# A change to a kernel

A Trainium2 kernel in raw Bass. Each change is traced through the code before it is run; then its result is given, and at the end why.

## The inputs

The reference program's inputs, by name, type and shape:

~~~text
x: float32 [1250, 1024]
src: int32 [20000]
dst: int32 [20000]
L0_gnn_rms_w: float32 [1024]
L0_gnn_W_down: float32 [1024, 256]
L0_gnn_Wl: float32 [256, 256]
L0_gnn_Wr: float32 [256, 256]
L0_gnn_att: float32 [4, 64]
L0_gnn_W_up: float32 [256, 1024]
L0_ffn_w_gate: float32 [352, 1024]
L0_ffn_w_up: float32 [352, 1024]
L0_ffn_w_down: float32 [1024, 352]
~~~

## The kernel

This version passes the check below. Parts that the changes do not touch are left out, as marked.

~~~python
from contextlib import ExitStack
import concourse.bass as bass
from concourse import mybir
N, IN, HID, H, D = 1250, 1024, 256, 4, 64
E, INTER, FP4 = 20000, 352, 16
P = 128
NB = 10
BN = N // NB
TILES = -(-E // P)
STEPS = TILES + NB - 1
PAIRS = STEPS // 2
PADDED = STEPS + 6
KC = IN // P
CH = 2 * BN
CHUNKS = N // CH
W2 = 2 * HID
D1 = D + 1
ROW = H * D1
GU = 2 * INTER
NQ = IN // FP4
NQH = INTER // FP4
EXT = 2 * H + 1
EXT_AT = HID // 16
WORD = 4
BIG = 1e30
FAR = 5000.0
RING = 4
UP_BANKS = ((3, 4), (5, 6))
DOWN_BANKS = (0, 3)
FIRST_BLOCKS = NB - 2
SPLIT = 112
QCOLS = (P, P, INTER - 2 * P)
MAGIC = 1.5 * 2.0 ** 22
class Chain:
    def __init__(self, engine, semaphore):
        self.engine, self.semaphore, self.base, self.k = engine, semaphore, 0, 0
    def mark(self, instruction):
        instruction.then_inc(self.semaphore, 1)
        self.k += 1
    def settle(self):
        self.engine.wait_ge(self.semaphore, self.base + self.k)
    def link(self, instruction):
        self.mark(instruction)
        self.settle()
    def enter(self, index, each):
        self.before, self.each = self.base + self.k, each
        self.base, self.k = self.before + index * each, 0
    def leave(self, times):
        assert self.k == self.each, self.k
        self.base, self.k = self.before + times * self.each, 0
def gnn_ffn(nc, x, xT, src, dst, rms, w_down, w_lr, att, w_up, f_gu, f_down, out, xl_table, gu_table, dn_table):
    fp32, i32 = mybir.dt.float32, mybir.dt.int32
    ALU, ACT, AX = mybir.AluOpType, mybir.ActivationFunctionType, mybir.AxisListType
    ctx = ExitStack()
    with ctx:
        def sb(name, shape, dt=fp32):
            return ctx.enter_context(nc.sbuf_tensor(name, shape, dt))
        def sem(name):
            return ctx.enter_context(nc.semaphore(name))
        arena = sb("arena", [P, STEPS * ROW])
        gathered = arena[:, :].rearrange("p (s f) -> p s f", f=ROW)
        class Cursor:
            def __init__(self, at=0):
                self.at = at
            def take(self, *shape, parts=P):
                size = 1
                for n in shape:
                    size *= n
                view = arena[0:parts, self.at:self.at + size]
                self.at += size
                assert self.at <= STEPS * ROW
                if len(shape) == 1:
                    return view
                names = "abcd"[:len(shape)]
                return view.rearrange(f"p ({' '.join(names)}) -> p {' '.join(names)}",
                                      **{c: n for c, n in zip(names[1:], shape[1:])})
# ... lines 77 to 84 left out
        centred = c0.take(2, W2, parts=BN)
        self_sum = c0.take(2 * H, D, parts=BN)
        weighed_l = c0.take(2 * H, D, parts=BN)
        self_pos = c0.take(2 * H, parts=BN)
        xl_sb = c0.take(NB, ROW, parts=BN)
        count_i = c0.take(STEPS).bitcast(i32)
        slide_i = c0.take(P + 3).bitcast(i32)
        QUANTISER_AT = STEPS * ROW - 5 * IN - KC * P
# ... lines 93 to 101 left out
        xl_back = c1.take(NB, ROW, parts=BN)
# ... lines 103 to 106 left out
        BACK_STEPS = -(-c1.at // ROW)
# ... lines 108 to 123 left out
        xr_all = sb("xr_all", [P, 3 * H * 256 + 3 * 256])
        xr_sb = xr_all[0:BN, 0:NB * ROW].rearrange("p (b f) -> p b f", b=NB)
# ... lines 126 to 132 left out
        ident = slide[:, 1:P + 1]
        att_row = sb("att_row", [P, HID])
# ... lines 135 to 137 left out
        target_column = sb("target_column", [1, STEPS], i32)
# ... lines 139 to 141 left out
        msg = sb("msg", [P, 2, 2 * ROW])
        scratch = sb("scratch", [P, 4 * HID])
        onehotT = sb("onehotT", [BN, 2, 2, P])
# ... lines 145 to 159 left out
        psum = ctx.enter_context(nc.psum_tensor("psum", [P, 8, 512], fp32))
        bank = [psum[:, n, :] for n in range(8)]
# ... lines 162 to 197 left out
        var_ready, power_ready, h_ready, h_copied, lr_ready, centred_ready, rows_done = (
            sem(n) for n in ("var_ready", "power_ready", "h_ready", "h_copied", "lr_ready", "centred_ready",
                             "rows_done"))
# ... lines 201 to 203 left out
        q_exact_in, q_exact = sem("q_exact_in"), sem("q_exact")
        gathered_in = [sem(f"gathered_in{r}") for r in range(RING)]
        weighed = sem("weighed")
        onehot_ready, onehotT_ready, onehotT_copied, xr_ready, msg_added, act_ready, att_done = (
            sem(n) for n in ("onehot_ready", "onehotT_ready", "onehotT_copied", "xr_ready", "msg_added",
                             "act_ready", "att_done"))
        seg_turned, seg_copied = sem("seg_turned"), sem("seg_copied")
        pairs_ready, pairs_copied, ends_ready, ends_turned, runs_ready, runs_turned, max_ready, max_turned = (
            sem(n) for n in ("pairs_ready", "pairs_copied", "ends_ready", "ends_turned",
# ... lines 213 to 226 left out
        def in_bytes(view):
            return view.bitcast(mybir.dt.uint8)
        def row_at(base, offset, size):
            return in_bytes(base)[:, bass.ds(offset, size * WORD)].bitcast(fp32)
        sums_all = psum[0:BN, 0:5, :].rearrange("p a b -> p (a b)")
        rel_all, score_all, ext_all = rel[:, :], score[:, :, :].rearrange("p s h -> p (s h)"), xr_all[:, 0:STEPS * EXT]
        def group_at(base, i, g, words):
            return row_at(base, g * words * WORD if i is None else i * (4 * words * WORD) + g * words * WORD, words)
        def per_head(slot):
            return msg[:, slot, :].rearrange("p (a e) -> p a e", e=D1)
        block = ctx.enter_context(nc.Block())
        DOWN, FULL, TAIL = range(3)
        TAIL_ROWS = GU % P
        DOWN_TILES, FULL_TILES = IN // (2 * P), GU // P
# ... lines 241 to 247 left out
        WQ_STORES = 1 + 2 * DOWN_TILES + FULL_TILES
        def is_first(kind, n):
            return kind == DOWN and isinstance(n, int) and n == 0
        def load_weights(sp, kind, n):
            if kind == DOWN:
                sp.dma_start(q_in[:, 0:2 * INTER].rearrange("p (j i) -> p j i", j=2),
                             f_down[bass.ds(n * 2 * P, 2 * P), :].rearrange("(j p) i -> p j i", j=2)).then_inc(wq_in, 16)
            else:
                first = FULL_TILES * P if kind == TAIL else n * P
                rows = rows_in[kind]
                sp.dma_start(q_in[0:rows, :], f_gu[bass.ds(first, rows), :]).then_inc(wq_in, 16)
# ... lines 259 to 290 left out
            def next_weights(kind, n, after_kind, after):
                sp.wait_ge(q_exact_in, order[after_kind](after) + 1)
                load_weights(sp, kind, n)
                store_quantised(sp, after_kind, after)
# ... lines 295 to 345 left out
        def _(act):
            def exact_below(kind, n):
                rows, width = rows_in[kind], width_of[kind]
                act.wait_ge(q_exact_in, order[kind](n) + 1)
                nc.scalar.activation(q_w[0:rows, 0:width], q_v[0:rows, 0:width], ACT.Copy,
                                     scale=1.0 - 2.0 ** -24).then_inc(q_exact, 1)
            def weights_out(kind, n):
                if not is_first(kind, n):
                    act.wait_ge(wq_stored, stored_before[kind](n))
                for half in range(2):
                    act.wait_ge(wq_turned, 2 * order[kind](n) + half + 1)
                    columns = bank[6 + half][:, :].rearrange("p (c n) -> p c n", c=4)
                    if kind != DOWN:
                        rows = rows_in[kind]
                        nc.scalar.activation(q_turned[:, 4 * half:4 * half + 4, 0:rows], columns[:, :, 0:rows],
                                             ACT.Copy).then_inc(wq_copied, 1)
                    elif half == 0:
                        nc.scalar.activation(q_turned[:, 0:4, :], columns, ACT.Copy).then_inc(wq_copied, 1)
                    else:
                        nc.scalar.activation(q_turned[0:QCOLS[2], 4:6, :], columns[0:QCOLS[2], 0:2, :],
                                             ACT.Copy).then_inc(wq_copied, 1)
            act.wait_ge(seg_turned, 1)
            nc.scalar.activation(seg_pair, bank[2][0:PAIRS, 0:2 * P], ACT.Copy).then_inc(seg_copied, 1)
            exact_below(DOWN, 0)
            act.wait_ge(c_ready, 1)
            nc.scalar.activation(cT, bank[4][:, 0:2].unsqueeze(2).broadcast_to([P, 2, BN]), ACT.Copy).then_inc(c_copied, 1)
            act.wait_ge(cw_ready, 1)
            nc.scalar.activation(cW, bank[5][0:BN, :], ACT.Copy).then_inc(cw_copied, 1)
            weights_out(DOWN, 0)
            with act.Fori(0, CHUNKS) as c:
                for half in range(2):
                    act.wait_ge(h_ready, 2 * c + half + 1)
                    nc.scalar.activation(hT[:, half, :], bank[half][:, 0:CH], ACT.Copy).then_inc(h_copied, 1)
                exact_below(FULL, c)
                weights_out(FULL, c)
            def onehots_out(g, slot):
                nc.scalar.activation(onehotT[:, slot, :, :],
                                     bank[slot][0:BN, 0:2 * P].rearrange("p (u e) -> p u e", u=2),
                                     ACT.Copy).then_inc(onehotT_copied, 1)
            act.wait_ge(onehotT_ready, 1)
            onehots_out(0, 0)
            act.wait_ge(onehotT_ready, 2)
            onehots_out(1, 1)
            with act.Fori(0, DOWN_TILES - 1) as i:
                exact_below(DOWN, i + 1)
                weights_out(DOWN, i + 1)
            exact_below(TAIL, 0)
            weights_out(TAIL, 0)
            def leaky(g, slot):
                act.wait_ge(msg_added, g + 1)
                m = per_head(slot)[:, :, 0:D]
                nc.scalar.activation(m, m, ACT.Relu, scale=0.8).then_inc(act_ready, 1)
            leaky(0, 0)
            act.wait_ge(onehotT_ready, 3)
            act.wait_ge(xr_ready, 1)
            onehots_out(2, 0)
            leaky(1, 1)
            with act.Fori(0, (PAIRS - 3) // 2) as i:
                for u in range(2):
                    g, slot = 2 * i + 2 + u, u
                    act.wait_ge(onehotT_ready, g + 2)
                    act.wait_ge(xr_ready, g)
                    onehots_out(g + 1, 1 - slot)
                    leaky(g, slot)
            leaky(PAIRS - 1, 0)
            for n in range(2):
                act.wait_ge(pairs_ready, n + 1)
                nc.scalar.activation(m_e[:, 2 * n:2 * n + 2, :], bank[n][0:PAIRS, :].rearrange("p (h e) -> p h e", h=2),
                                     ACT.Copy).then_inc(pairs_copied, 1)
            act.wait_ge(exp_in, 1)
            nc.scalar.activation(extras[:, :, 0:H], score[:, :, :], ACT.Exp).then_inc(exp_done, 1)
            nc.scalar.activation(extras[:, :, H:2 * H], extras[:, :, H:2 * H], ACT.Exp, scale=-1.0).then_inc(exp_done, 1)
            def attended_out(b, slot):
                act.wait_ge(attended_turned, b + 1)
                if not isinstance(b, int):
                    act.wait_ge(up_ready, 2 * b - 2)
                nc.scalar.activation(attendedT[:, slot, :, :],
                                     bank[(0, 7)[slot]][:, 0:2 * BN].rearrange("p (c n) -> p c n", c=2),
                                     ACT.Copy).then_inc(attended_copied, 1)
            attended_out(0, 0)
            attended_out(1, 1)
# ... lines 427 to 429 left out
            def normalise(b):
                nc.scalar.activation(f_y, x1[:, bass.ds(b, 1), :].rearrange("p a f -> p (a f)"), ACT.Identity,
                                     bias=shift[:, bass.ds(b, 1)], scale=r_y[:, bass.ds(b, 1)]).then_inc(normed, 1)
            def below_x(b):
                act.wait_ge(x_rounding_in, b + 1)
                nc.scalar.activation(f_w, f_v, ACT.Copy, scale=1.0 - 2.0 ** -24).then_inc(x_exact, 1)
            def xqT_out(b):
                for half in range(2):
                    act.wait_ge(xq_turned, 2 * b + half + 1)
                    nc.scalar.activation(xqT[:, 4 * half:4 * half + 4, :],
                                         bank[1 + half][:, 0:4 * BN].rearrange("p (c n) -> p c n", c=4),
                                         ACT.Copy).then_inc(xq_copied, 1)
            def gate_silu(b):
                act.wait_ge(gu_ready, b + 1)
                nc.scalar.activation(h_s, bank[5][0:BN, 0:INTER], ACT.Silu).then_inc(gate_read, 1)
            def below_h(b):
                act.wait_ge(h_rounding_in, b + 1)
                nc.scalar.activation(h_w, h_v, ACT.Copy, scale=1.0 - 2.0 ** -24).then_inc(h_exact, 1)
            def hqT_out(b):
                act.wait_ge(hq_turned, b + 1)
                nc.scalar.activation(hqT[:, 0:2, :], bank[7][:, 0:2 * BN].rearrange("p (c n) -> p c n", c=2),
                                     ACT.Copy).then_inc(hq_copied, 1)
                nc.scalar.activation(hqT[0:QCOLS[2], 2, :], bank[7][0:QCOLS[2], 2 * BN:3 * BN],
                                     ACT.Copy).then_inc(hq_copied, 1)
            act.wait_ge(norm_in, 1)
            normalise(0)
# ... lines 456 to 484 left out
        def _(dve):
# ... lines 486 to 535 left out
                def b3(a):
                    return a.rearrange("p (g e) -> p g e", e=FP4)
                def per_block(a):
                    return a[0:n, 0:blocks].unsqueeze(2).broadcast_to([n, blocks, FP4])
# ... lines 540 to 551 left out
            Q_LINKS = 8
            def quantise_weights(kind, n):
                rows, width, number = rows_in[kind], width_of[kind], order[kind](n)
                dve.wait_ge(wq_in, 16 * number + 16)
                if not is_first(kind, n):
                    dve.wait_ge(wq_turned, 2 * number)
                quantise(*(a[0:rows, 0:width] for a in (q_in, q_v, q_w, q_m, q_out)), rows, width, q_exact_in, q_exact,
                         number + 1).then_inc(wq_ready, 1)
# ... lines 560 to 595 left out
            link(nc.vector.tensor_tensor(r_y[:, :], r_y[:, :], r_t[:, :], ALU.mult))
            dve.wait_ge(cw_copied, 1)
            dve.wait_ge(att_in, 16)
            with dve.Fori(0, CHUNKS) as c:
                own.enter(c, 10 + Q_LINKS)
                quantise_weights(FULL, c)
                for u in range(2):
                    dve.wait_ge(lr_ready, 2 * c + u + 1)
# ... lines 604 to 606 left out
                for u in range(2):
                    block_u = bass.ds(2 * c + u, 1)
                    for rows, first in ((xl_sb, 0), (xr_sb, HID)):
                        mark(nc.vector.tensor_scalar(
                            rows[:, block_u, :].rearrange("p a (h e) -> p (a h) e", e=D1)[:, :, 0:D],
                            centred[:, u, first:first + HID].rearrange("p (h d) -> p h d", h=H),
                            r_y[:, block_u], None, ALU.mult))
                settle()
                two = bass.ds(2 * c, 2)
                xl_two = xl_sb[:, two, :].rearrange("p u (h e) -> p (u h) e", e=D1)
                xr_two = xr_sb[:, two, :].rearrange("p u (h e) -> p (u h) e", e=D1)
                att_two = att_row[0:BN, :].rearrange("p (h d) -> p h d", h=H).unsqueeze(1).broadcast_to([BN, 2, H, D])
                def split(a):
                    return a.rearrange("p (u h) d -> p u h d", u=2)
                mark(nc.vector.scalar_tensor_tensor(split(weighed_l), split(xl_two[:, :, 0:D]), 0.2, att_two, ALU.mult, ALU.mult))
                link(nc.vector.tensor_tensor(self_sum, xl_two[:, :, 0:D], xr_two[:, :, 0:D], ALU.add))
                mark(nc.vector.tensor_reduce(xl_two[:, :, D], weighed_l, AX.X, ALU.add))
                link(nc.vector.tensor_scalar(self_sum, self_sum, 0.8, 0.0, ALU.mult, ALU.max))
                link(nc.vector.tensor_tensor(split(self_sum), split(self_sum), att_two, ALU.mult))
                link(nc.vector.tensor_reduce(self_pos, self_sum, AX.X, ALU.add))
                nc.vector.scalar_tensor_tensor(xr_two[:, :, D], self_pos, -1.0, xl_two[:, :, D], ALU.mult,
                                               ALU.subtract).then_inc(rows_done, 1)
                dve.wait_ge(rows_done, c + 1)
            own.leave(CHUNKS)
            def onehots(i, g):
                nc.vector.tensor_tensor(onehot[:, g % 4, :, :], count_row[:, 0:BN].unsqueeze(1).broadcast_to([P, 2, BN]),
                                        group_at(rel_all, i, g, 2).unsqueeze(2).broadcast_to([P, 2, BN]),
                                        ALU.is_equal).then_inc(onehot_ready, 1)
            for g in range(4):
                onehots(None, g)
            with dve.Fori(0, DOWN_TILES - 1) as i:
                own.enter(i, Q_LINKS)
                quantise_weights(DOWN, i + 1)
            own.leave(DOWN_TILES - 1)
            quantise_weights(TAIL, 0)
            def add_source(i, g):
                slot, before = g % 2, 0 if i is None else 4 * i
                for u in range(2):
                    dve.wait_ge(gathered_in[(2 * slot + u) % RING], 16 * (g // 2 + 1) if i is None else 32 * i + 16 * (g // 2 + 1))
                dve.wait_ge(xr_ready, before + g + 1)
                nc.vector.tensor_tensor(msg[:, slot, :].rearrange("p (u f) -> p u f", u=2),
                                        psum[:, 2 + 2 * slot:4 + 2 * slot, 0:ROW],
                                        group_at(arena[:, :], i, g, 2 * ROW).rearrange("p (u f) -> p u f", u=2),
                                        ALU.add).then_inc(msg_added, 1)
            def weigh(i, g):
                slot, before = g % 2, 0 if i is None else 4 * i
                dve.wait_ge(act_ready, before + g + 1)
                m = per_head(slot)[:, :, 0:D].rearrange("p (u h) d -> p u h d", u=2)
                nc.vector.tensor_tensor(m, m, att_row[:, :].rearrange("p (h d) -> p h d", h=H).unsqueeze(1).broadcast_to(
                    [P, 2, H, D]), ALU.mult).then_inc(weighed, 1)
            def sum_score(i, g):
                dve.wait_ge(weighed, (0 if i is None else 4 * i) + g + 1)
                nc.vector.tensor_reduce(group_at(score_all, i, g, 2 * H), per_head(g % 2), AX.X, ALU.add).then_inc(att_done, 1)
            add_source(None, 0)
            weigh(None, 0)
            add_source(None, 1)
            sum_score(None, 0)
            dve.wait_ge(onehotT_ready, 1)
            onehots(None, 4)
            with dve.Fori(0, (PAIRS - 3) // 4) as i:
                for g in (2, 3, 4, 5):
                    weigh(i, g - 1)
                    dve.wait_ge(att_done, 4 * i + g - 1)
                    add_source(i, g)
                    sum_score(i, g - 1)
                    dve.wait_ge(onehotT_ready, 4 * i + g)
                    onehots(i, g + 3)
            weigh(None, PAIRS - 2)
            dve.wait_ge(att_done, PAIRS - 2)
            add_source(None, PAIRS - 1)
            sum_score(None, PAIRS - 2)
            weigh(None, PAIRS - 1)
            sum_score(None, PAIRS - 1)
            dve.wait_ge(pairs_copied, 2)
            for h in range(H):
# ... lines 682 to 690 left out
            nc.vector.tensor_tensor_scan(run_r[:, 0:PAIRS][:, ::-1], turned[:, 3, :][:, ::-1], turned[:, 1, :][:, ::-1],
                                         -BIG, ALU.add, ALU.max).then_inc(runs_ready, 1)
            dve.wait_ge(runs_turned, 2)
            link(nc.vector.tensor_scalar(carry[:, 8:12], bank[5][0:PAIRS, 0:H], carry[:, 4:5], None, ALU.add))
# ... lines 695 to 713 left out
            nc.vector.tensor_tensor(extras[:, :, H:2 * H], extras[:, :, H:2 * H],
                                    extras[:, :, 2 * H:EXT].broadcast_to([P, STEPS, H]), ALU.mult).then_inc(shifted, 1)
            def weigh_source(i, g, slot):
                for u in range(2):
                    rel_at = g * 2 * WORD + u * WORD
                    nc.vector.tensor_scalar(wide_onehot[:, slot, u, :], count_row[:, 0:BN],
                                            row_at(rel_all, rel_at if i is None else i * (8 * WORD) + rel_at, 1),
                                            None, ALU.is_equal)
                def part(base, words):
                    at = g * 2 * words * WORD
                    return row_at(base, at if i is None else i * (8 * words * WORD) + at, 2 * words)
                rows = part(arena[:, :], ROW).rearrange("p (u h e) -> p u h e", u=2, h=H)[:, :, :, 0:D]
                nc.vector.tensor_tensor(
                    rows, rows,
                    part(ext_all, EXT).rearrange("p (u e) -> p u e", u=2)[:, :, 0:H].unsqueeze(3).broadcast_to([P, 2, H, D]),
# ... lines 729 to 748 left out
            link(nc.vector.tensor_scalar(self_score[:, :, :], self_score[:, :, :], 1e-16, None, ALU.add))
            link(nc.vector.reciprocal(self_score[:, :, :], self_score[:, :, :]))
            link(nc.vector.tensor_tensor(merged.rearrange("p b (h d) -> p b h d", h=H),
                                         xl_back[:, :, :].rearrange("p b (h e) -> p b h e", h=H)[:, :, :, 0:D],
                                         own_p[:, :, :].unsqueeze(3).broadcast_to([BN, NB, H, D]),
                                         ALU.mult))
            for n in range(NB // 2):
# ... lines 756 to 758 left out
            def attend(b, slot):
                nc.vector.tensor_tensor(attended[:, slot, :].rearrange("p (h d) -> p h d", h=H),
                                        merged[:, bass.ds(b, 1), :].rearrange("p a (h d) -> p (a h) d", h=H),
                                        self_score[:, bass.ds(b, 1), :].rearrange("p a h -> p (a h)").unsqueeze(2).broadcast_to([BN, H, D]),
                                        ALU.mult).then_inc(attended_ready, 1)
# ... lines 764 to 786 left out
            own.leave(NB // 2 - 1)
            def normalisers(first, last, number):
                part = slice(first, last)
                nc.vector.tensor_scalar(r_a[:, part], mean_var[:, part, 1], 1e-5, None, ALU.add).then_inc(f_var_ready, 1)
                dve.wait_ge(f_power_ready, number)
                link(nc.vector.tensor_tensor(r_t[:, part], r_y[:, part], r_y[:, part], ALU.mult))
                link(nc.vector.tensor_tensor(r_t[:, part], r_t[:, part], r_a[:, part], ALU.mult))
                link(nc.vector.tensor_scalar(r_t[:, part], r_t[:, part], -0.5, 1.5, ALU.mult, ALU.add))
                link(nc.vector.tensor_tensor(r_y[:, part], r_y[:, part], r_t[:, part], ALU.mult))
                nc.vector.scalar_tensor_tensor(shift[:, part], mean_var[:, part, 0], -1.0, r_y[:, part], ALU.mult,
                                               ALU.mult).then_inc(norm_in, 1)
            normalisers(0, FIRST_BLOCKS, 1)
            def quantise_x(b):
                dve.wait_ge(normed, b + 1)
                if not isinstance(b, int) or b:
                    dve.wait_ge(xq_turned, 2 * b)
                quantise(f_y, f_v, f_w, f_m, f_q, BN, IN, x_rounding_in, x_exact, b + 1).then_inc(xq_ready, 1)
            def hidden(b):
                dve.wait_ge(gate_read, b + 1)
                nc.vector.tensor_tensor(h_y, h_s, bank[6][0:BN, 0:INTER], ALU.mult).then_inc(gu_used, 1)
                dve.wait_ge(gu_used, b + 1)
                if not isinstance(b, int) or b:
                    dve.wait_ge(hq_turned, b)
                quantise(h_y, h_v, h_w, h_m, h_q, BN, INTER, h_rounding_in, h_exact, b + 1).then_inc(hq_ready, 1)
            def second_residual(b):
                for half in range(2):
                    dve.wait_ge(down_ready, 2 * b + half + 1)
                    row = x1[:, bass.ds(b, 1), half * 512:half * 512 + 512].rearrange("p a f -> p (a f)")
                    done = nc.vector.tensor_tensor(row, row, bank[DOWN_BANKS[half]][0:BN, :], ALU.add)
                done.then_inc(out_ready, 1)
# ... lines 817 to 833 left out
        def _(pe):
# ... lines 835 to 862 left out
            def turn_weights(kind, n):
                pe.wait_ge(wq_ready, order[kind](n) + 1)
                for half in range(2):
                    if not is_first(kind, n):
                        pe.wait_ge(wq_copied, 2 * order[kind](n) + half - 1)
                    if kind != DOWN:
                        rows = rows_in[kind]
                        for c in range(4):
                            k = 4 * half + c
                            last = nc.tensor.transpose(bank[6 + half][:, c * P:c * P + rows],
                                                       q_out[0:rows, k * P:k * P + P], ident[0:rows, 0:rows])
                    else:
                        for k in range(2) if half == 0 else (2,):
                            for j in range(2):
                                c = 2 * k + j if half == 0 else j
                                last = nc.tensor.transpose(bank[6 + half][0:QCOLS[k], c * P:c * P + P],
                                                           q_out[:, j * INTER + k * P:j * INTER + k * P + QCOLS[k]], ident)
                    last.then_inc(wq_turned, 1)
            turn_weights(DOWN, 0)
            pe.wait_ge(ends_ready, 1)
            mm(bank[4][0:PAIRS, 8:9], slide[0:PAIRS, 0:PAIRS], carry[:, 1:2], start=True, stop=True)
            mm(bank[4][0:PAIRS, 9:10], slide[0:PAIRS, 2:PAIRS + 2], carry[:, 0:1], start=True, stop=True).then_inc(ends_turned, 1)
            pe.wait_ge(xT_in, 16)
            with pe.Fori(0, CHUNKS) as c:
# ... lines 887 to 898 left out
                turn_weights(FULL, c)
            def turn_onehots(g, onehot_slot):
                slot = onehot_slot % 2
                pe.wait_ge(onehot_ready, g + 1)
                for u in range(2):
                    last = nc.tensor.transpose(bank[slot][0:BN, u * P:(u + 1) * P], onehot[:, onehot_slot, u, :], ident)
                last.then_inc(onehotT_ready, 1)
            def target_rows(g, slot, columns):
                pe.wait_ge(onehotT_copied, g + 1)
                for u in range(2):
                    last = mm(bank[2 + 2 * slot + u][:, 0:ROW], onehotT[:, slot, u, :],
                              xr_all[0:BN, bass.ds(columns[u], ROW)], start=True, stop=True)
                last.then_inc(xr_ready, 1)
            def columns_of(table, first, count, width):
                _, columns = nc.values_load_multi_w_load_instructions(
                    table[0:1, bass.ds(first, count)], engines=[pe.engine], min_val=0, max_val=(NB - 1) * width,
                    skip_runtime_bounds_check_because="every entry is a block's number times the width")
                return columns
            turn_onehots(0, 0)
            turn_onehots(1, 1)
            pe.wait_ge(rows_done, CHUNKS)
            columns = columns_of(target_column, 0, 4, ROW)
            target_rows(0, 0, columns[0:2])
            target_rows(1, 1, columns[2:4])
            with pe.Fori(0, DOWN_TILES - 1) as i:
                turn_weights(DOWN, i + 1)
            turn_weights(TAIL, 0)
            turn_onehots(2, 2)
            with pe.Fori(0, (PAIRS - 3) // 4) as i:
                columns = columns_of(target_column, 8 * i + 4, 8, ROW)
                for u in range(4):
                    g, slot = 4 * i + 2 + u, u % 2
                    pe.wait_ge(onehotT_copied, g)
                    turn_onehots(g + 1, (3 + u) % 4)
                    pe.wait_ge(msg_added, g - 1)
                    target_rows(g, slot, columns[2 * u:2 * u + 2])
            pe.wait_ge(msg_added, PAIRS - 2)
            target_rows(PAIRS - 1, 0, columns_of(target_column, STEPS - 2, 2, ROW))
            pe.wait_ge(att_done, PAIRS)
            pairs = score[:, :, :].rearrange("p (q u) h -> p u h q", u=2)
            for n in range(2):
# ... lines 940 to 951 left out
            nc.tensor.transpose(bank[5][0:PAIRS, 0:H], run_l[:, 0:PAIRS], ident[0:H, 0:H])
            nc.tensor.transpose(bank[5][0:PAIRS, H:2 * H], run_r[:, 1:PAIRS + 1], ident[0:H, 0:H]).then_inc(runs_turned, 1)
            pe.wait_ge(max_ready, 1)
            for n in range(2):
# ... lines 956 to 969 left out
            def sum_step(i, g, slot, columns):
                pe.wait_ge(weighted_ready, g + 1 if i is None else 4 * i + g + 1)
                for u in range(2):
                    def part(base, words):
                        at = (2 * g + u) * words * WORD
                        return row_at(base, at if i is None else i * (8 * words * WORD) + at, words)
                    mm(sums_all[:, bass.ds(columns[u], HID)], wide_onehot[:, slot, u, :],
                       part(arena[:, :], ROW).rearrange("p (h e) -> p h e", e=D1)[:, :, 0:D], start=False, stop=True,
                       skip_group_check=True)
                    last = mm(bank[5][0:BN, bass.ds(columns[u] >> 4, EXT)], wide_onehot[:, slot, u, :], part(ext_all, EXT),
                              start=False, stop=True, skip_group_check=True)
                last.then_inc(step_summed, 1)
# ... lines 982 to 989 left out
            def turn_attended(b, slot):
                pe.wait_ge(attended_ready, b + 1)
                for c in range(2):
                    last = nc.tensor.transpose(bank[(0, 7)[slot]][:, c * BN:(c + 1) * BN],
                                               attended[:, slot, c * P:(c + 1) * P],
                                               ident[0:BN, 0:BN])
                last.then_inc(attended_turned, 1)
            def project_up(b, slot):
                pe.wait_ge(attended_copied, b + 1)
                if not isinstance(b, int):
                    pe.wait_ge(x1_ready, 2 * b - 2)
                for half in range(2):
                    for c in range(2):
                        last = mm(bank[UP_BANKS[slot][half]][0:BN, :], attendedT[:, slot, c, :],
                                  wu_sb[:, c, half * 512:half * 512 + 512], start=(c == 0), stop=(c == 1))
                    last.then_inc(up_ready, 1)
# ... lines 1006 to 1021 left out
            def turn_xq(b):
                pe.wait_ge(xq_ready, b + 1)
                for half in range(2):
                    for c in range(4):
                        k = 4 * half + c
                        last = nc.tensor.transpose(bank[1 + half][:, c * BN:(c + 1) * BN], f_q[:, k * P:(k + 1) * P],
                                                   ident[0:BN, 0:BN])
                    last.then_inc(xq_turned, 1)
            def gate_up(b):
                pe.wait_ge(xq_copied, 2 * b + 2)
                if not isinstance(b, int) or b:
                    pe.wait_ge(gu_used, b)
                for k in range(KC):
                    for half in range(2):
                        last = mm(bank[5 + half][0:BN, 0:INTER], xqT[:, k, :], gu_sb[:, k, half * INTER:(half + 1) * INTER],
                                  start=(k == 0), stop=(k == KC - 1))
                last.then_inc(gu_ready, 1)
            def turn_hq(b):
                pe.wait_ge(hq_ready, b + 1)
                for k in range(3):
                    last = nc.tensor.transpose(bank[7][0:QCOLS[k], k * BN:(k + 1) * BN], h_q[:, k * P:k * P + QCOLS[k]],
                                               ident[0:BN, 0:BN])
                last.then_inc(hq_turned, 1)
            def down(b):
                pe.wait_ge(hq_copied, 2 * b + 2)
                if not isinstance(b, int) or b:
                    pe.wait_ge(out_ready, b)
                for half in range(2):
                    for k in range(3):
                        last = mm(bank[DOWN_BANKS[half]][0:BN, :], hqT[0:QCOLS[k], k, :],
                                  dn_sb[0:QCOLS[k], k, half * 512:half * 512 + 512], start=(k == 0), stop=(k == 2))
                    last.then_inc(down_ready, 1)
# ... lines 1054 to 1069 left out
def kernel(x, src, dst, L0_gnn_rms_w, L0_gnn_W_down, L0_gnn_Wl, L0_gnn_Wr, L0_gnn_att, L0_gnn_W_up,
# ... lines 1071 to 1090 left out
    args = [nc.dram_tensor(name, a.shape, mybir.dt.from_np(a.dtype), kind="ExternalInput").ap()
            for name, a in arrays.items()]
    fp32 = mybir.dt.float32
    out = nc.dram_tensor("out", (N, IN), fp32, kind="ExternalOutput").ap()
    xl_table = nc.dram_tensor("xl_table", (N, ROW), fp32, kind="Internal").ap()
    gu_table = nc.dram_tensor("gu_table", (IN, GU), fp32, kind="Internal").ap()
    dn_table = nc.dram_tensor("dn_table", (INTER, IN), fp32, kind="Internal").ap()
# ... lines 1098 to 1101 left out
~~~

## The check

Each version is built for the chip and then run in the instruction-level simulator with its race detector on. The run must end, and the outputs must be finite and agree with the reference within bounds. A version can fail by a data race, a semaphore race, a deadlock, NaN or inf, wrong values, a read of memory that it has not written, or a refusal by the build. The simulator fills memory that was never written with NaN and refuses most reads of bytes that still belong to an earlier tile.

## Change 1, to the kernel above

~~~diff
--- before.py
+++ after.py
@@ -15,7 +15,7 @@
 CHUNKS = N // CH
 W2 = 2 * HID
 D1 = D + 1
-ROW = H * D1
+ROW = HID + H
 GU = 2 * INTER
 NQ = IN // FP4
 NQH = INTER // FP4
@@ -204,9 +204,8 @@
         q_exact_in, q_exact = sem("q_exact_in"), sem("q_exact")
         gathered_in = [sem(f"gathered_in{r}") for r in range(RING)]
         weighed = sem("weighed")
-        onehot_ready, onehotT_ready, onehotT_copied, xr_ready, msg_added, act_ready, att_done = (
-            sem(n) for n in ("onehot_ready", "onehotT_ready", "onehotT_copied", "xr_ready", "msg_added",
-                             "act_ready", "att_done"))
+        onehot_ready, onehotT_ready, onehotT_copied, msg_ready, line_copied, att_done = (
+            sem(n) for n in ("onehot_ready", "onehotT_ready", "onehotT_copied", "msg_ready", "line_copied", "att_done"))
         seg_turned, seg_copied = sem("seg_turned"), sem("seg_copied")
         pairs_ready, pairs_copied, ends_ready, ends_turned, runs_ready, runs_turned, max_ready, max_turned = (
             sem(n) for n in ("pairs_ready", "pairs_copied", "ends_ready", "ends_turned",
@@ -391,23 +390,24 @@
                 weights_out(DOWN, i + 1)
             exact_below(TAIL, 0)
             weights_out(TAIL, 0)
-            def leaky(g, slot):
-                act.wait_ge(msg_added, g + 1)
-                m = per_head(slot)[:, :, 0:D]
-                nc.scalar.activation(m, m, ACT.Relu, scale=0.8).then_inc(act_ready, 1)
-            leaky(0, 0)
+            def line_out(g, slot):
+                act.wait_ge(msg_ready, g + 1)
+                nc.scalar.activation(per_head(slot)[:, :, D].rearrange("p (u h) -> p u h", u=2),
+                                     psum[:, 2 + 2 * slot:4 + 2 * slot, HID:ROW], ACT.Copy).then_inc(line_copied, 1)
+            line_out(0, 0)
             act.wait_ge(onehotT_ready, 3)
-            act.wait_ge(xr_ready, 1)
             onehots_out(2, 0)
-            leaky(1, 1)
+            line_out(1, 1)
             with act.Fori(0, (PAIRS - 3) // 2) as i:
                 for u in range(2):
                     g, slot = 2 * i + 2 + u, u
                     act.wait_ge(onehotT_ready, g + 2)
-                    act.wait_ge(xr_ready, g)
+                    act.wait_ge(msg_ready, g)
                     onehots_out(g + 1, 1 - slot)
-                    leaky(g, slot)
-            leaky(PAIRS - 1, 0)
+                    act.wait_ge(att_done, g - 1)
+                    line_out(g, slot)
+            act.wait_ge(att_done, PAIRS - 2)
+            line_out(PAIRS - 1, 0)
             for n in range(2):
                 act.wait_ge(pairs_ready, n + 1)
                 nc.scalar.activation(m_e[:, 2 * n:2 * n + 2, :], bank[n][0:PAIRS, :].rearrange("p (h e) -> p h e", h=2),
@@ -596,8 +596,9 @@
             link(nc.vector.tensor_tensor(r_y[:, :], r_y[:, :], r_t[:, :], ALU.mult))
             dve.wait_ge(cw_copied, 1)
             dve.wait_ge(att_in, 16)
+            link(nc.vector.tensor_scalar(att_row[:, :], att_row[:, :], 0.8, None, ALU.mult))
             with dve.Fori(0, CHUNKS) as c:
-                own.enter(c, 10 + Q_LINKS)
+                own.enter(c, 9 + Q_LINKS)
                 quantise_weights(FULL, c)
                 for u in range(2):
                     dve.wait_ge(lr_ready, 2 * c + u + 1)
@@ -608,23 +609,22 @@
                     block_u = bass.ds(2 * c + u, 1)
                     for rows, first in ((xl_sb, 0), (xr_sb, HID)):
                         mark(nc.vector.tensor_scalar(
-                            rows[:, block_u, :].rearrange("p a (h e) -> p (a h) e", e=D1)[:, :, 0:D],
-                            centred[:, u, first:first + HID].rearrange("p (h d) -> p h d", h=H),
+                            rows[:, block_u, 0:HID].rearrange("p a f -> p (a f)"),
+                            centred[:, u, first:first + HID],
                             r_y[:, block_u], None, ALU.mult))
                 settle()
                 two = bass.ds(2 * c, 2)
-                xl_two = xl_sb[:, two, :].rearrange("p u (h e) -> p (u h) e", e=D1)
-                xr_two = xr_sb[:, two, :].rearrange("p u (h e) -> p (u h) e", e=D1)
+                xl_two, xr_two = (a[:, two, 0:HID].rearrange("p u (h d) -> p u h d", h=H) for a in (xl_sb, xr_sb))
+                xl_line, xr_line = (a[:, two, HID:ROW] for a in (xl_sb, xr_sb))
                 att_two = att_row[0:BN, :].rearrange("p (h d) -> p h d", h=H).unsqueeze(1).broadcast_to([BN, 2, H, D])
                 def split(a):
                     return a.rearrange("p (u h) d -> p u h d", u=2)
-                mark(nc.vector.scalar_tensor_tensor(split(weighed_l), split(xl_two[:, :, 0:D]), 0.2, att_two, ALU.mult, ALU.mult))
-                link(nc.vector.tensor_tensor(self_sum, xl_two[:, :, 0:D], xr_two[:, :, 0:D], ALU.add))
-                mark(nc.vector.tensor_reduce(xl_two[:, :, D], weighed_l, AX.X, ALU.add))
-                link(nc.vector.tensor_scalar(self_sum, self_sum, 0.8, 0.0, ALU.mult, ALU.max))
-                link(nc.vector.tensor_tensor(split(self_sum), split(self_sum), att_two, ALU.mult))
+                mark(nc.vector.scalar_tensor_tensor(split(weighed_l), xl_two, 0.25, att_two, ALU.mult, ALU.mult))
+                link(nc.vector.tensor_tensor(split(self_sum), xl_two, xr_two, ALU.add))
+                mark(nc.vector.tensor_reduce(xl_line, split(weighed_l), AX.X, ALU.add))
+                link(nc.vector.scalar_tensor_tensor(split(self_sum), split(self_sum), 0.0, att_two, ALU.max, ALU.mult))
                 link(nc.vector.tensor_reduce(self_pos, self_sum, AX.X, ALU.add))
-                nc.vector.scalar_tensor_tensor(xr_two[:, :, D], self_pos, -1.0, xl_two[:, :, D], ALU.mult,
+                nc.vector.scalar_tensor_tensor(xr_line, self_pos.rearrange("p (u h) -> p u h", u=2), -1.0, xl_line, ALU.mult,
                                                ALU.subtract).then_inc(rows_done, 1)
                 dve.wait_ge(rows_done, c + 1)
             own.leave(CHUNKS)
@@ -639,43 +639,33 @@
                 quantise_weights(DOWN, i + 1)
             own.leave(DOWN_TILES - 1)
             quantise_weights(TAIL, 0)
-            def add_source(i, g):
-                slot, before = g % 2, 0 if i is None else 4 * i
-                for u in range(2):
-                    dve.wait_ge(gathered_in[(2 * slot + u) % RING], 16 * (g // 2 + 1) if i is None else 32 * i + 16 * (g // 2 + 1))
-                dve.wait_ge(xr_ready, before + g + 1)
-                nc.vector.tensor_tensor(msg[:, slot, :].rearrange("p (u f) -> p u f", u=2),
-                                        psum[:, 2 + 2 * slot:4 + 2 * slot, 0:ROW],
-                                        group_at(arena[:, :], i, g, 2 * ROW).rearrange("p (u f) -> p u f", u=2),
-                                        ALU.add).then_inc(msg_added, 1)
             def weigh(i, g):
                 slot, before = g % 2, 0 if i is None else 4 * i
-                dve.wait_ge(act_ready, before + g + 1)
-                m = per_head(slot)[:, :, 0:D].rearrange("p (u h) d -> p u h d", u=2)
-                nc.vector.tensor_tensor(m, m, att_row[:, :].rearrange("p (h d) -> p h d", h=H).unsqueeze(1).broadcast_to(
-                    [P, 2, H, D]), ALU.mult).then_inc(weighed, 1)
+                dve.wait_ge(msg_ready, before + g + 1)
+                nc.vector.scalar_tensor_tensor(
+                    per_head(slot)[:, :, 0:D].rearrange("p (u h) d -> p u h d", u=2),
+                    psum[:, 2 + 2 * slot:4 + 2 * slot, 0:HID].rearrange("p u (h d) -> p u h d", h=H), 0.0,
+                    att_row[:, :].rearrange("p (h d) -> p h d", h=H).unsqueeze(1).broadcast_to([P, 2, H, D]),
+                    ALU.max, ALU.mult).then_inc(weighed, 1)
             def sum_score(i, g):
                 dve.wait_ge(weighed, (0 if i is None else 4 * i) + g + 1)
+                dve.wait_ge(line_copied, (0 if i is None else 4 * i) + g + 1)
                 nc.vector.tensor_reduce(group_at(score_all, i, g, 2 * H), per_head(g % 2), AX.X, ALU.add).then_inc(att_done, 1)
-            add_source(None, 0)
             weigh(None, 0)
-            add_source(None, 1)
+            weigh(None, 1)
             sum_score(None, 0)
             dve.wait_ge(onehotT_ready, 1)
             onehots(None, 4)
             with dve.Fori(0, (PAIRS - 3) // 4) as i:
                 for g in (2, 3, 4, 5):
-                    weigh(i, g - 1)
                     dve.wait_ge(att_done, 4 * i + g - 1)
-                    add_source(i, g)
+                    weigh(i, g)
                     sum_score(i, g - 1)
                     dve.wait_ge(onehotT_ready, 4 * i + g)
                     onehots(i, g + 3)
-            weigh(None, PAIRS - 2)
             dve.wait_ge(att_done, PAIRS - 2)
-            add_source(None, PAIRS - 1)
+            weigh(None, PAIRS - 1)
             sum_score(None, PAIRS - 2)
-            weigh(None, PAIRS - 1)
             sum_score(None, PAIRS - 1)
             dve.wait_ge(pairs_copied, 2)
             for h in range(H):
@@ -722,7 +712,8 @@
                 def part(base, words):
                     at = g * 2 * words * WORD
                     return row_at(base, at if i is None else i * (8 * words * WORD) + at, 2 * words)
-                rows = part(arena[:, :], ROW).rearrange("p (u h e) -> p u h e", u=2, h=H)[:, :, :, 0:D]
+                rows = part(arena[:, :], ROW).rearrange("p (u f) -> p u f", u=2)[:, :, 0:HID].rearrange(
+                    "p u (h d) -> p u h d", h=H)
                 nc.vector.tensor_tensor(
                     rows, rows,
                     part(ext_all, EXT).rearrange("p (u e) -> p u e", u=2)[:, :, 0:H].unsqueeze(3).broadcast_to([P, 2, H, D]),
@@ -749,7 +740,7 @@
             link(nc.vector.tensor_scalar(self_score[:, :, :], self_score[:, :, :], 1e-16, None, ALU.add))
             link(nc.vector.reciprocal(self_score[:, :, :], self_score[:, :, :]))
             link(nc.vector.tensor_tensor(merged.rearrange("p b (h d) -> p b h d", h=H),
-                                         xl_back[:, :, :].rearrange("p b (h e) -> p b h e", h=H)[:, :, :, 0:D],
+                                         xl_back[:, :, 0:HID].rearrange("p b (h d) -> p b h d", h=H),
                                          own_p[:, :, :].unsqueeze(3).broadcast_to([BN, NB, H, D]),
                                          ALU.mult))
             for n in range(NB // 2):
@@ -903,12 +894,20 @@
                 for u in range(2):
                     last = nc.tensor.transpose(bank[slot][0:BN, u * P:(u + 1) * P], onehot[:, onehot_slot, u, :], ident)
                 last.then_inc(onehotT_ready, 1)
-            def target_rows(g, slot, columns):
-                pe.wait_ge(onehotT_copied, g + 1)
+            def messages(i, g, columns):
+                slot, before = g % 2, 0 if i is None else 4 * i
+                pe.wait_ge(onehotT_copied, before + g + 1)
                 for u in range(2):
-                    last = mm(bank[2 + 2 * slot + u][:, 0:ROW], onehotT[:, slot, u, :],
-                              xr_all[0:BN, bass.ds(columns[u], ROW)], start=True, stop=True)
-                last.then_inc(xr_ready, 1)
+                    mm(bank[2 + 2 * slot + u][:, 0:ROW], onehotT[:, slot, u, :],
+                       xr_all[0:BN, bass.ds(columns[u], ROW)], start=True, stop=False)
+                for u in range(2):
+                    landings = 16 * (g // 2 + 1)
+                    pe.wait_ge(gathered_in[2 * slot + u], landings if i is None else 32 * i + landings)
+                    at = (2 * g + u) * ROW * WORD
+                    last = mm(bank[2 + 2 * slot + u][:, 0:ROW], ident,
+                              row_at(arena[:, :], at if i is None else i * (8 * ROW * WORD) + at, ROW),
+                              start=False, stop=True)
+                last.then_inc(msg_ready, 1)
             def columns_of(table, first, count, width):
                 _, columns = nc.values_load_multi_w_load_instructions(
                     table[0:1, bass.ds(first, count)], engines=[pe.engine], min_val=0, max_val=(NB - 1) * width,
@@ -916,24 +915,25 @@
                 return columns
             turn_onehots(0, 0)
             turn_onehots(1, 1)
-            pe.wait_ge(rows_done, CHUNKS)
-            columns = columns_of(target_column, 0, 4, ROW)
-            target_rows(0, 0, columns[0:2])
-            target_rows(1, 1, columns[2:4])
             with pe.Fori(0, DOWN_TILES - 1) as i:
                 turn_weights(DOWN, i + 1)
             turn_weights(TAIL, 0)
+            pe.wait_ge(rows_done, CHUNKS)
+            columns = columns_of(target_column, 0, 4, ROW)
+            messages(None, 0, columns[0:2])
             turn_onehots(2, 2)
+            messages(None, 1, columns[2:4])
             with pe.Fori(0, (PAIRS - 3) // 4) as i:
                 columns = columns_of(target_column, 8 * i + 4, 8, ROW)
-                for u in range(4):
-                    g, slot = 4 * i + 2 + u, u % 2
-                    pe.wait_ge(onehotT_copied, g)
-                    turn_onehots(g + 1, (3 + u) % 4)
-                    pe.wait_ge(msg_added, g - 1)
-                    target_rows(g, slot, columns[2 * u:2 * u + 2])
-            pe.wait_ge(msg_added, PAIRS - 2)
-            target_rows(PAIRS - 1, 0, columns_of(target_column, STEPS - 2, 2, ROW))
+                for g in (2, 3, 4, 5):
+                    pe.wait_ge(onehotT_copied, 4 * i + g)
+                    turn_onehots(4 * i + g + 1, (g + 1) % 4)
+                    pe.wait_ge(weighed, 4 * i + g - 1)
+                    pe.wait_ge(line_copied, 4 * i + g - 1)
+                    messages(i, g, columns[2 * g - 4:2 * g - 2])
+            pe.wait_ge(weighed, PAIRS - 2)
+            pe.wait_ge(line_copied, PAIRS - 2)
+            messages(None, PAIRS - 1, columns_of(target_column, STEPS - 2, 2, ROW))
             pe.wait_ge(att_done, PAIRS)
             pairs = score[:, :, :].rearrange("p (q u) h -> p u h q", u=2)
             for n in range(2):
@@ -974,7 +974,7 @@
                         at = (2 * g + u) * words * WORD
                         return row_at(base, at if i is None else i * (8 * words * WORD) + at, words)
                     mm(sums_all[:, bass.ds(columns[u], HID)], wide_onehot[:, slot, u, :],
-                       part(arena[:, :], ROW).rearrange("p (h e) -> p h e", e=D1)[:, :, 0:D], start=False, stop=True,
+                       part(arena[:, :], ROW)[:, 0:HID], start=False, stop=True,
                        skip_group_check=True)
                     last = mm(bank[5][0:BN, bass.ds(columns[u] >> 4, EXT)], wide_onehot[:, slot, u, :], part(ext_all, EXT),
                               start=False, stop=True, skip_group_check=True)
~~~

### Trace

1. The diff, in order.
 - `ROW = HID + H`: still 260; every row becomes 256 features followed by 4 line values.
 - Semaphores: `xr_ready`, `msg_added`, `act_ready` go; `msg_ready`, `line_copied` come.
 - ACT: `leaky` becomes `line_out`, copying PSUM columns 256:260 of banks 2,3 or 4,5 into column D of `msg`.
 - DVE setup: `att_row` scaled by 0.8 in place; chunk chain count 10 becomes 9; xl/xr rows use the new layout.
 - DVE pair loop: `add_source` removed; `weigh` reads PSUM columns 0:256 directly.
 - `weigh_source`, `merged`, `sum_step`: slices follow the layout.
 - PE: `target_rows` becomes `messages`, adding the gathered row through `ident`; the order around the weight loops changes.

2. Constants: TILES = 157, STEPS = 166, PAIRS = 83. The ACT loop runs 40 trips of 2 (g = 2..81), and DVE and PE run 20 trips of 4 (g = 2..81). Pair 82 comes last on all three. Sizes do not grow.

3. Does the chain count hold? Printed marks per chunk: 4 row scalings, `weighed_l`, the add, the reduce to `xl_line`, one `scalar_tensor_tensor`, the reduce to `self_pos`. That is 9, matching `own.enter(c, 9 + Q_LINKS)`; the old body gave 10 the same way. The new `link` on `att_row` stands before the loop, so `enter` folds it into `before`. `xl_line` is only marked, but two later links settle it before `xr_line` reads it.

4. Is the arithmetic the same? With `att_row` = 0.8a, 0.25 × 0.8a = 0.2a gives the old line. relu(m) × 0.8a equals relu(0.8m) × a. The last statement still gives −self_pos − xl_line. `msg` has 520 words per slot, 8 × 65, so `per_head` stays valid. Values agree on the printed lines; any reader of `att_row` or of rows in the omitted lines cannot be judged.

5. Can the identity matmul spread a bad partition? It sums over all partitions, so one NaN row of `arena` would reach all 128 outputs, unlike the old elementwise add. `sum_step` already contracts the same rows against `wide_onehot`, where zero times NaN would also spread, so those rows must be finite. `ident` is a live operand of earlier transposes. The accumulation is `start=True, stop=False` in bank 2, then bank 3, then `start=False` in each. The Trainium skill's PSUM page puts the clearing of has_written bits per bank and quadrant, so bank 3's start leaves bank 2's bits alone. The closing matmuls add.

6. Gather waits: step 2g+u uses ring 2(g%2)+u with 16(g//2+1) landings. g = 2: 32 on rings 0 and 1. i = 10, g = 3: true pair 43, 320 + 32 = 352 = 16 × 22, right. g = 82 literal: 672 = 16 × 42, right. DVE loses its own wait but reaches the rows after `msg_ready`, which PE raises behind that wait; later in-place writes by `weigh_source` are therefore ordered (its end is left out).

7. Deadlock? PE does the weight loops, then waits `rows_done`, which DVE finished earlier. messages(0) needs `onehotT_copied` 1, messages(1) needs 2; ACT raised both before its weight loop. ACT line_out(0) needs `msg_ready` 1, then `onehotT_ready` 3 from turn_onehots(2, 2), which precedes messages(1). At g = 2, PE waits copied 2, turns pair 3, waits `weighed` 1 and `line_copied` 1, then copied 3 from onehots_out(2). ACT then needs `onehotT_ready` 4, `msg_ready` 2, `att_done` 1, `msg_ready` 3; DVE gives `att_done` 1 after line_out(0). Middle g = 43: PE asks `weighed` 42, DVE is past weigh(41). Last: PE asks 81 and 81, ACT asks `att_done` 81, all reached from pair 80 before pair 82. No cycle appears.

8. Slot reuse in SBUF. onehotT slot (g+1)%2 is rewritten after `msg_ready` ≥ g, so messages(g−1) is finished. `msg` slot g%2 is rewritten by weigh(g) and by line_out(g) after `att_done` ≥ g−1, so sum_score(g−2) has read it. sum_score waits both `weighed` and `line_copied`. ACT writes only column D and DVE only 0:D, disjoint words.

9. PSUM reuse by PE: messages(g) writes the banks of pair g−2 after `weighed` ≥ g−1 and `line_copied` ≥ g−1, so both readers of pair g−2 are finished. Write-after-read is closed. Onehot banks 0,1 are protected by `onehotT_copied`.

10. Are the two readers themselves ordered? ACT: `act.wait_ge(msg_ready, g + 1)`, then reads `psum[:, 2 + 2 * slot:4 + 2 * slot, HID:ROW]`. DVE: `dve.wait_ge(msg_ready, before + g + 1)`, then reads `psum[:, 2 + 2 * slot:4 + 2 * slot, 0:HID]`. For g = 0 both are freed by `msg_ready` = 1 and read banks 2 and 3 on all 128 partitions. `weigh` waits on no `line_copied` of its own pair, and `line_out` on no `weighed` of its own pair. For g = 2 the other waits are `att_done` ≥ 1 on both sides, again giving no mutual order. The same holds at g = 43 and g = 82.

11. Does disjoint columns save it? The Trainium skill's PSUM page says two engines on one bank and quadrant collide even with disjoint columns, and names ScalarE read with VectorE read among the measured cases; the readers get wrong data. The old code had one reader of these banks, the DVE add, so this exposure is new. Both are whole-partition reads, so different quadrants do not help. The overlap is likely: ACT reads 8 words while DVE streams 512.

12. Operand legality: `scalar_tensor_tensor` has one PSUM input and one SBUF input, which the PSUM page permits. The ACT copy reads fp32 PSUM into SBUF. `messages` takes SBUF operands and 260 columns, under 512. Nothing is refused there.

13. Weighing: values, counts, waits and progress close on the printed lines. The one unclosed access is the concurrent read of banks 2,3 (then 4,5) by ACT and DVE from the first pair, a PSUM bank conflict with no ordering. The remaining doubt is whether the race detector counts two reads as a conflict. Forecast: failure by a data race of the bank-conflict kind.

Verdict before the run: it fails with a data race (chance of passing: 37 in 100).

### Result

The version failed with a data race.

~~~text
PsumBankConflict: PSUM bank conflict (core 0): Activation READ(psum) and the earlier DVE READ(psum) both use PSUM bank 2, partitions 0-31, and nothing orders them: the earlier instruction is DVE instruction #257 and engine Activation is only synchronized with DVE instructions through #256.
Prior Instruction I-1556 : DVE TensorScalarPtr wait:S[msg_ready]>=1 out=[dt.float32@msg_set:[[1040, 128], [65, 8], [1, 64]]] in=[dt.float32@psum_set+1024:[[4096, 128], [512, 2], [1, 256]], 0, dt.float32@att_row_set:[[256, 128], [0, 2], [1, 256]]] op0=AluOpType.max reverse0=False op1=AluOpType.mult reverse1=False apply_transpose=False is_tensor_scalar_addr=False is_scalar_tensor_tensor=True is_tensor_tensor_scan=False negate_second_output=False  update:S[weighed]++1
Current Instruction I-975 : ACT Activation wait:S[msg_ready]>=1 out=[dt.float32@msg_set+64:[[1040, 128], [65, 8]]] in=[dt.float32@psum_set+1280:[[4096, 128], [512, 2], [1, 4]], 0, 1, 0] func=ActivationFunctionType.Copy  update:S[line_copied]++1
~~~

## Trying a fix

Step 10 found it: DVE I-1556, `weigh(None, 0)`, and Activation I-975, `line_out(0, 0)`, both wait only for `msg_ready` >= 1 and read bank 2; DVE #257 is the unsynchronized read. `line_out` must also wait for its own pair's `weighed`, which covers every pair.

~~~diff
--- before.py
+++ after.py
@@ -393,4 +393,5 @@
             def line_out(g, slot):
                 act.wait_ge(msg_ready, g + 1)
+                act.wait_ge(weighed, g + 1)
                 nc.scalar.activation(per_head(slot)[:, :, D].rearrange("p (u h) -> p u h", u=2),
                                      psum[:, 2 + 2 * slot:4 + 2 * slot, HID:ROW], ACT.Copy).then_inc(line_copied, 1)
~~~

`weighed` >= g + 1 puts each `line_out` behind the DVE read of the same banks, and PE's existing waits order reuse. `weigh(g)` never needs `line_copied` of pair g, and `sum_score(g)` follows it, so no cycle appears. `weighed` rises only on DVE, in order. The remaining risk is a fault hidden behind the first one, perhaps in left-out lines or in the moved `gathered_in` waits. Chance of passing: 82 in 100.

The patched version passed the check.

The pass confirms that the added `weighed` wait removes the reported conflict and that no second fault follows in the simulator; the patched version was not run on a chip. It cures the fault: ACT now reads a pair's banks only after DVE has finished with them. Given up is the overlap of those two reads. The older wait on `msg_ready` in `line_out` is now redundant, since `weigh` has already waited for that count.

## Why change 1 failed

The rule that decides the case is in the Trainium skill's PSUM page: engines must be kept apart per bank and 32-partition quadrant, two reads included, and disjoint columns do not help.

Before the change, `add_source` on DVE was the one reader of these banks in the pair loop. `leaky` worked on `msg` in SBUF, and PE refilled a bank only after `msg_added`.

By that page, overlapping reads of this kind on a chip raise `PSUM_COLLISION`, and colliding readers mostly get wrong data.

The trace in hindsight. The forecast was right. Steps 10 and 11 decided it. Step 5 overreaches: "contracts the same rows", hence "must be finite". Of each gathered row `sum_step` contracts only the features, `0:D` per head before and `0:HID` after, 256 of 260 words, so that contraction alone proves nothing about the four line columns that `messages` now also multiplies by `ident`. The patched version, which keeps `messages`, met no NaN.

The recounted figures hold: 9 marks, 83 pairs, landings 32, 352 and 672. The doubt in step 13 is settled: the detector reports READ against READ. Steps 4 and 6 left parts open on omitted lines, as they state.

To carry over. When a change lets two of PE, ACT and DVE access one PSUM bank in the same 32-partition quadrant, by reads or writes, check that a chain of waits, direct or through another engine, puts one access after the completion of the other. A shared wait on the producing matmul does not order two readers, and disjoint columns in the same quadrant do not separate them.
